# A change to a kernel

A Trainium2 kernel in raw Bass. Each change is traced through the code before it is run; then its result is given, and at the end why.

## The inputs

The reference program's inputs, by name, type and shape:

~~~text
x: float32 [625, 512]
src: int32 [10000]
dst: int32 [10000]
edge_type_3: int32 [10000]
edge_weight1: float32 [10000, 1]
node_type_3: int32 [625]
L0_gnn_W_rel: float32 [3, 512, 512]
L0_gnn_b_rel: float32 [3, 512]
L0_gnn_W_self: float32 [3, 512, 512]
L0_gnn_b_self: float32 [3, 512]
L1_gnn_W_l: float32 [3, 512, 512]
L1_gnn_W_r: float32 [3, 512, 512]
L1_gnn_b: float32 [3, 512]
L1_gnn_ln_g: float32 [3, 512]
L1_gnn_ln_b: float32 [3, 512]
L2_gnn_eps: float32 [4]
L2_gnn_We: float32 [4, 1, 512]
L2_gnn_be: float32 [4, 512]
L2_gnn_W1: float32 [4, 512, 512]
L2_gnn_b1: float32 [4, 512]
L2_gnn_gamma: float32 [4, 512]
L2_gnn_beta: float32 [4, 512]
L2_gnn_W2: float32 [4, 512, 512]
L2_gnn_b2: float32 [4, 512]
L3_gnn_W_l: float32 [512, 512]
L3_gnn_W_r: float32 [512, 512]
L3_gnn_b: float32 [512]
~~~

## The kernel

This version passes the check below. Parts that the changes do not touch are left out, as marked.

~~~python
from contextlib import ExitStack
import numpy as np
import concourse.bass as bass
from concourse import mybir
ALU = mybir.AluOpType
ACT = mybir.ActivationFunctionType
AX_X = mybir.AxisListType.X
F32 = mybir.dt.float32
BF16 = mybir.dt.bfloat16
F32R = mybir.dt.float32r
I32 = mybir.dt.int32
P = 128
N = 625
D = 512
E = 10000
NT = -(-N // P)
NP = NT * P
KT = D // P
EP = 125
EC = E // EP
R = N // NT
ND = R + 1
C2 = N + 1
HC = (312, 314)
NB = NT * NT
TE = (E + NB * (P - 1)) // P
SG = 10
NSG = EC // SG
CG = 17
NCG = TE // CG
GR = 13
MR = 3
NREC = 4
PK = 5
NW = -(-TE // PK)
NREL = 3
NL1 = 3
NL2 = 4
ZR = 5
SR = 6
HI, LO = 0, 1
THREE = ((HI, HI), (HI, LO), (LO, HI))
LN_EPS = 1e-5
RBANK = (5, 6, 0, 1, 2, 3, 4, 5, 6, 0, 1, 2, 3, 4, 5)
FIRST = (1, 2, 4, 6, 8)
SECOND = (3, 5, 7, 9, 10)
HJOBS = ((0, 0), (1, 0), (0, 1), (1, 1), (2, 0), (2, 1), (3, 0), (3, 1))
HBANKS = (0, 1, 2, 3, 4, 7, 5, 6)
KGROUPS = ((0,), (1,), (2, 3))
WSRC = (0, 1, 2, 3, 4, 5, 7, 6, 9, 8, 11, 10, 12, 13, 14, 15, 16, 17, 18, 19, 21, 20)
B_REL, B_SELF, B1, B2, B3, WE, BE = 0, 3, 6, 9, 13, 14, 18
NROW = 22
LCH = 8
LW = TE * P // LCH
SMALL = 11
APAD = -(-NT * N // 8) * 8
# ... lines 57 to 59 left out
    def __init__(self, eng, sem):
        self.eng, self.sem, self.n = eng, sem, 0
    def link(self, ins):
        self.n += 1
        ins.then_inc(self.sem, 1)
        self.eng.wait_ge(self.sem, self.n)
def build(nc, x, src, dst, etype, ew, ntype, weights, b_rel, b_self, b1_l1, ln_g, ln_b,
          eps, we, be, cols, b2, b3, out):
    rw_d = nc.dram_tensor("rows_split", (2, NROW, D), F32).ap()
    xr_d = nc.dram_tensor("rel_rows", (NREL * N, D), F32).ap()
    sl_d = nc.dram_tensor("edge_src_rows", (1, TE * P), F32).ap()
    wl_d = nc.dram_tensor("edge_w_rows", (2, TE * P), F32).ap()
    with ExitStack() as ctx:
        def sb(name, shape, dt=F32):
            return ctx.enter_context(nc.sbuf_tensor(name, shape, dt))
        def sem(name):
            return ctx.enter_context(nc.semaphore(name))
        def region(name, nbytes):
            ctx.enter_context(nc.sbuf_tensor(name, [P, nbytes // 4], F32))
            return nc.sbuf_base - nbytes
        def at(base, off, name, shape, dt=F32):
            return nc.alloc_sbuf_tensor_at(name, shape, dt, offset=base + off)
        B = sb("block_in", [P, NT, D])
        X = sb("x_cur", [P, NT, D])
        H = sb("work", [P, NT, D])
        W = [sb(f"w{i}", [P, 2, KT, D], F32R) for i in range(2)]
        WS = sb("w_stage", [P, KT, D])
        z_at = region("z_region", ZR * 2 * D * 4)
        XT = at(z_at, 0, "xT", [P, 2, KT, C2], F32R)
        Z = at(z_at, 0, "z_parts", [P, ZR, 2, D], F32R)
        g_at = region("g_region", 2 * NT * D * 4)
        XS = at(g_at, 0, "x_parts", [P, 2, NT, D], F32R)
        GT = XS[:, :, :, :].rearrange("p a n d -> p (a n d)")[:, 0:2 * KT * C2]\
            .rearrange("p (a k n) -> p a k n", a=2, k=KT)
        small = [g_at]
        def early(name, shape, dt=F32):
            n = 4
            for s in shape[1:]:
                n *= s
            a = small[0]
            small[0] += -(-n // 32) * 32
            return nc.alloc_sbuf_tensor_at(name, shape, dt, offset=a)
# ... lines 102 to 136 left out
        AT = at(a_at, 0, "adjT", [P, 2, APAD], F32R)[:, :, 0:NT * N].rearrange("p a (s n) -> p a s n", s=NT)
        SD = at(a_at, 0, "onehot_dst_b", [P, 2, CG, P], BF16)
        TC = at(a_at, APAD * 4, "counts", [P, NT, N])
        YB = at(a_at, 0, "rel_rows_out", [P, 2 * NT, D])
        l_at = region("l_region", TE * P * 4)
        L = at(l_at, 0, "gather_lhs", [P, TE, P], F32R)
        L1 = L[:, :, :].rearrange("p t e -> p (t e)").rearrange("p (c w) -> p c w", c=LCH)
        L0 = L1.bitcast(F32)
        SS = at(l_at, 0, "onehot_src_b", [P, 2, CG, P], BF16)
        G = [at(l_at, 8704 + 2048 * i, f"gathered{i}", [P, D]) for i in range(GR)]
        M = at(l_at, 8704 + 2048 * GR, "gathered_parts", [P, MR, 2, D], F32R)
        OHL = at(l_at, 0, "slot_low", [EP, 2, SG, P], F32R)
        EQ = at(l_at, 10240, "slot_high", [EP, 2, SG, TE])
        RH = [at(l_at, 18432 + 16384 * i, f"slot_recs{i}", [EP, SG, NREC, TE], F32R) for i in range(2)]
        oh = at(l_at, 34816, "oh", [EP, NB, EC])
        run = at(l_at, 42816, "run", [EP, NB, EC])
        S = sb("onehot_dst", [P, SR, ND], F32R)
        BREL = at(g_at, 14336, "b_rel_parts", [2, NREL, D], F32R)
        BSELF = at(g_at, 14336, "b_self_parts", [NREL, 2, D], F32R)
        BIAS = sb("bias_parts", [2, 2, D], F32R)
        r_at = region("row_region", 2 * D * 4)
        ROW = at(r_at, 0, "ln_rows", [P, 2, D])
        TYP = at(r_at, 0, "type_onehot", [NREL, N], F32R)
        RW = ROW[0:NROW, 0, :]
        RWH = H[0:NROW, 0, :].bitcast(F32R)
        RWL = H[0:NROW, 1, :].bitcast(F32R)
        slf = sb("slf", [P, TE])
        rowi = sb("rowi", [P, TE], I32)
        dlf = sb("dlf", [P, TE])
        wt = sb("wt", [P, TE])
# ... lines 167 to 189 left out
        HR = H[:, :, :].rearrange("p t d -> p (t d)")[:, 0:KT * C2].rearrange("p (k n) -> p k n", k=KT)
        ps = ctx.enter_context(nc.psum_tensor("ps", [P, 8, D], F32))
# ... lines 192 to 232 left out
        xr_out = sem("rel_rows_stored")
        gath = [sem(f"gathered{i}_in") for i in range(GR)]
        m_hi = sem("m_hi")
        s0_made = sem("s0_made")
# ... lines 237 to 243 left out
        self_done = sem("self_done")
        self_out = sem("self_out")
        y_done = sem("y_done")
        y_hi = sem("y_hi")
        y_out = sem("y_out")
        bself_in = sem("b_self_in")
        bias_in = [sem(f"bias{i}_in") for i in range(2)]
        row_in = sem("ln_rows_in")
        tr_done = sem("tr_done")
        tr_hi = sem("tr_hi")
        tr_out = sem("tr_out")
        deg_done = sem("deg_done")
        deg_made = sem("deg_made")
        an_made = sem("an_made")
        at_hi = sem("at_hi")
        at_made = sem("at_made")
        o_done = sem("o_done")
        ln_var = sem("ln_var")
        ln_sd = sem("ln_sd")
        x_made = sem("x_made")
        b_made = sem("b_made")
        sum_made = sem("sum_made")
        xs_hi = sem("xs_hi")
        xs_made = sem("xs_made")
        xs_rows = sem("xs_rows_in")
        x_added = sem("x_added")
        gat_done = sem("gather_done")
        z_hi = sem("z_hi")
        z_made = sem("z_made")
        z_free = sem("z_free")
        s_made = sem("s_made")
        acc_done = sem("acc_done")
        g_made = sem("g_made")
        ht_done = sem("ht_done")
        ht_raw = sem("ht_raw")
        bn_var = sem("bn_var")
        bn_sd = sem("bn_sd")
        ht_norm = sem("ht_norm")
        ht_hi = sem("ht_hi")
        ht_out = sem("ht_out")
        w2_done = sem("w2_done")
        sg_in = sem("sg_in")
        sg_out = sem("sg_out")
        o_made = sem("o_made")
        o_out = sem("o_out")
        dve_step = sem("dve_step")
        pool_step = sem("pool_step")
        TR_L1 = [NT + NT * l for l in range(NL1)]
        TR_L2 = [NT + NT * NL1 + NT * l for l in range(NL2)]
        TR_L3 = NT + NT * NL1 + NT * NL2
        Y_L1 = [NT * l for l in range(NL1 + 1)]
        XM_L1 = [NT * l for l in range(NL1)]
        XM_L3 = NT * (NL1 + 1)
        WJ_L1 = [6, 8, 10, 20]
        WJ_L2 = [12 + 2 * l for l in range(NL2)]
        TR_MEAN = [*TR_L1, TR_L3]
        XM_MEAN = [*XM_L1, XM_L3]
        TCB = TC[:, :, :].rearrange("p s (d n) -> p (s d) n", n=R)
        PIECES = [min(4, NB - 4 * k) for k in range(7)]
        def counted(k):
            return ps[:, k, :].rearrange("p (b n) -> p b n", n=P)[:, 0:PIECES[k], 0:R]
        def columns(bank):
            return ps[:, bank, 0:KT * R].rearrange("p (k m) -> p k m", m=R)
        block = ctx.enter_context(nc.Block())
        def wpieces(j):
            return KT * (j + 1)
        @block.sync
        def _(sp):
            def w_load(j):
                if j:
                    sp.wait_ge(w_split, wpieces(j - 1))
                sp.dma_start(WS[:, :, :], weights[WSRC[j]].rearrange("(k p) n -> p k n", p=P)).then_inc(ws_in, 16)
            def bias_load(k, row):
                sp.dma_start(BIAS[:, k % 2, :].bitcast(F32), rw_d[:, row, :]).then_inc(bias_in[k % 2], 16)
            def ln_load(l):
                for i, r in ((0, ln_g), (1, ln_b)):
                    sp.dma_start(ROW[:, i, :], r[l:l + 1, :].broadcast_to([P, D])).then_inc(row_in, 16)
            def xs_row_load(l):
                for a in (HI, LO):
                    for q, row in ((R, WE + l), (R + 1, WE + l), (R + 2, BE + l)):
                        sp.dma_start(XS[q:q + 1, a, :, :].bitcast(F32),
                                     rw_d[a:a + 1, row:row + 1, :].broadcast_to([1, NT, D])).then_inc(xs_rows, 16)
            for t, d in ((e_src, src), (e_dst, dst), (e_typ, etype), (e_w, ew)):
                sp.dma_start(t[:, :], d).then_inc(edges_in, 16)
            r0 = 0
            for r, k in ((b_rel, NREL), (b_self, NREL), (b1_l1, NL1), (b2, NL2), (b3, 1), (we, NL2), (be, NL2)):
                sp.dma_start(ROW[r0:r0 + k, 0, :], r[0:k, :]).then_inc(rows_in, 16)
                r0 += k
            for n in range(NT):
                sp.dma_start(B[0:R, n, :], x[n * R:(n + 1) * R, :]).then_inc(x_in, 16)
            w_load(0)
            for n in range(NT):
                q = n * R
                while q < (n + 1) * R:
                    e = min((n + 1) * R, (q // P + 1) * P)
                    sp.dma_start(nti[q - n * R:e - n * R, n:n + 1], ntype[q % P:q % P + e - q, q // P:q // P + 1],
                                 allow_slow_non_contiguous=True).then_inc(small_in, 16)
                    q = e
            sp.dma_start(eps1[:, :], eps.broadcast_to([P, NL2])).then_inc(small_in, 16)
            sp.dma_start(colt[:, :, :, :], cols).then_inc(small_in, 16)
            sp.wait_ge(rows_split, 1)
            sp.dma_start(rw_d[HI, :, :], RWH.bitcast(F32)).then_inc(rows_out, 16)
            sp.dma_start(rw_d[LO, :, :], RWL.bitcast(F32)).then_inc(rows_out, 16)
            sp.wait_ge(rows_out, 32)
            sp.dma_start(BREL[:, :, :].bitcast(F32), rw_d[:, B_REL:B_REL + NREL, :]).then_inc(brel_in, 16)
            w_load(1)
            w_load(2)
            def rel_rows(q):
                rows = YB[0:R, q, :] if q < 2 * NT else X[0:R, q - 2 * NT, :]
                sp.wait_ge(yb_out, q + 1)
                sp.dma_start(xr_d[q * R:(q + 1) * R, :], rows).then_inc(xr_out, 16)
            for q in range(NREL * NT):
                rel_rows(q)
            sp.dma_start(BSELF[:, :, :].bitcast(F32), rw_d[:, B_SELF:B_SELF + NREL, :].rearrange("a r d -> r a d"))\
                .then_inc(bself_in, 16)
            w_load(3)
            w_load(4)
            sp.wait_ge(rec_low, 1)
            sp.dma_start(sl_d.rearrange("o (t e) -> (o t) e", e=P), tr_sl[:, :]).then_inc(rec_out, 16)
            sp.dma_start(wl_d.rearrange("a (t e) -> t a e", e=P), tr_w[:, :, :].bitcast(F32)).then_inc(rec_out, 16)
            w_load(5)
            w_load(6)
            w_load(7)
            sp.wait_ge(agg_done, NT)
            for k in range(2):
                bias_load(k, B1 + k)
            ln_load(0)
            xs_row_load(0)
            w_load(8)
            sp.wait_ge(rec_out, 32)
            sp.wait_ge(m_free, TE)
            for c in range(LCH):
                sp.dma_start(L0[:, c, :], sl_d[:, c * LW:(c + 1) * LW].broadcast_to([P, LW])).then_inc(l_raw, 16)
            w_load(9)
            sp.wait_ge(x_made, XM_L1[1] + NT)
            ln_load(1)
            bias_load(2, B1 + 2)
            w_load(10)
            w_load(11)
            sp.wait_ge(x_made, XM_L1[2] + NT)
            ln_load(2)
            bias_load(3, B2)
            w_load(12)
            for c in range(LCH):
                sp.wait_ge(l_set, c + 1)
                sp.dma_start(L0[R:R + 2, c, :], wl_d[:, c * LW:(c + 1) * LW]).then_inc(l_rows, 16)
            w_load(13)
            for l in range(NL2):
                w_load(14 + 2 * l)
                if l == 0:
                    sp.wait_ge(o_done, NT * NL1)
                else:
                    sp.wait_ge(w2_done, NT * l)
                bias_load(4 + l, B2 + l + 1 if l < NL2 - 1 else B3)
                if l < NL2 - 1:
                    sp.wait_ge(ht_done, 8 * (l + 1))
                    xs_row_load(l + 1)
                w_load(15 + 2 * l)
            for n in range(NT):
                sp.wait_ge(o_made, n + 1)
                sp.dma_start(out[n * R:(n + 1) * R, :], H[0:R, n, :]).then_inc(o_out, 16)
            sp.wait_ge(o_out, 16 * NT)
        @block.gpsimd
        def _(gp):
            chain = Chain(gp, pool)
            link = chain.link
            gp.memset(tri[:, :], 1.0).then_inc(tri0, 1)
            gp.memset(ident[:, :], 0.0).then_inc(tri0, 1)
            gp.memset(pone[:, :], 1.0).then_inc(tri0, 1)
            gp.memset(ones[:, :], 1.0).then_inc(consts, 1)
            gp.memset(onef[:, :], 1.0).then_inc(consts, 1)
            gp.iota(iota_b[:, :], [[1, NB]], base=0, channel_multiplier=0,
                    allow_small_or_imprecise_dtypes=True).then_inc(consts, 1)
            gp.wait_ge(tri0, 3)
            gp.affine_select(out=tri[:, :], in_=tri[:, :], compare_op=ALU.is_gt, fill=0.0, base=0,
                             pattern=[[1, P]], channel_multiplier=-1).then_inc(consts, 1)
            gp.affine_select(out=ident[:, :], in_=ident[:, :], compare_op=ALU.not_equal, fill=1.0, base=0,
                             pattern=[[-1, P]], channel_multiplier=1).then_inc(consts, 1)
            gp.affine_select(out=pone[:, :], in_=pone[:, :], compare_op=ALU.is_ge, fill=0.0, base=-(R + 2),
                             pattern=[[0, 1]], channel_multiplier=1).then_inc(consts, 1)
            gp.iota(iota_t[:, :], [[1, TE]], base=0, channel_multiplier=0,
                    allow_small_or_imprecise_dtypes=True).then_inc(consts, 1)
            gp.iota(iota1[:, :], [[1, P]], base=0, channel_multiplier=0,
                    allow_small_or_imprecise_dtypes=True).then_inc(consts, 1)
            gp.iota(iotar[:, :], [[1, P]], base=1, channel_multiplier=0,
                    allow_small_or_imprecise_dtypes=True).then_inc(consts, 1)
            gp.iota(pidx[:, :], [[0, 1]], base=1, channel_multiplier=1,
                    allow_small_or_imprecise_dtypes=True).then_inc(consts, 1)
            def w_low(j, k):
                gp.wait_ge(w_hi, KT * j + k + 1)
                gp.tensor_tensor(W[j % 2][:, LO, k, :], WS[:, k, :], W[j % 2][:, HI, k, :].bitcast(F32),
                                 ALU.subtract).then_inc(w_split, 1)
            def w_lows(j):
                for k in range(KT):
                    w_low(j, k)
            gp.wait_ge(rec_made, 1)
            gp.wait_ge(xr_out, 16 * NREL * NT)
            for t in range(TE):
                if t >= GR:
                    gp.wait_ge(m_made, t - GR + 1)
                gp.indirect_dma_start(G[t % GR][:, :], None, xr_d,
                                      bass.IndirectOffsetOnAxis(ap=rowi[:, t:t + 1], axis=0)).then_inc(gath[t % GR], 16)
            for j in range(7, 12):
                w_lows(j)
            for n in range(NT):
                gp.wait_ge(x_made, XM_L1[2] + n + 1)
                gp.wait_ge(b_made, n + 1)
                gp.tensor_tensor(B[0:R, n, :], X[0:R, n, :], B[0:R, n, :], ALU.add).then_inc(sum_made, 1)
            w_lows(12)
            w_lows(13)
            def dst_onehot(g):
                if g >= SR:
                    gp.wait_ge(z_free, g - SR + 1)
                t = g % TE
                gp.tensor_scalar(S[:, g % SR, 0:R], iota1[:, 1:R + 1], dlf[:, t:t + 1], None,
                                 ALU.is_equal).then_inc(s_made, 1)
            for l in range(NL2):
                for t in range(TE):
                    dst_onehot(l * TE + t)
                    if l and t == SR - 1:
                        for n in range(NT):
                            gp.wait_ge(xs_made, l * NT + n + 1)
                            gp.tensor_tensor(X[0:R, n, :], XS[0:R, HI, n, :].bitcast(F32),
                                             XS[0:R, LO, n, :].bitcast(F32), ALU.add).then_inc(x_added, 1)
                    if l and t in W1_LOW:
                        w_low(12 + 2 * l, W1_LOW.index(t))
                    if l and t in W2_LOW:
                        w_low(13 + 2 * l, W2_LOW.index(t))
            w_lows(20)
            w_lows(21)
        @block.tensor
        def _(pe):
            def transposes(bank, rows):
                for k in range(KT):
                    mm = pe.transpose(ps[:, bank, k * R:(k + 1) * R], rows[:, k * P:(k + 1) * P], ident[0:R, 0:R])
                mm.then_inc(tr_done, 1)
            def natural(bank, lt, w, n, first=True, last=True):
                for k in range(KT):
                    for a, b in THREE:
                        mm = pe.matmul(ps[0:R, bank, :], lt[:, a, k, n * R:(n + 1) * R], w[:, b, k, :],
                                       start=first and k == 0 and (a, b) == THREE[0],
                                       stop=last and k == KT - 1 and (a, b) == THREE[-1])
                return mm
            def zeros(bank, open_, rows=P):
                return pe.matmul(ps[0:rows, bank, :], zero[:, 0:rows], zero[:, :], start=open_, stop=not open_)
            def word(which, i):
                reg = words[i % 2]
                pe.reg_load(reg, packed[0:1, which, i:i + 1])
                return pe.snap(reg)
            def field(w, shift, mask, top):
                return nc.s_assert_within(pe.snap((w >> shift) & mask), 0, top,
                                          skip_runtime_bounds_check_because="packed on the chip from bucket numbers")
            words = [pe.alloc_register(f"tile_word{i}") for i in range(2)]
            def bias(bank, k):
                return pe.matmul(ps[0:R, bank, :], one2[:, 0:R], BIAS[:, k % 2, :], start=True, stop=False)
            pe.wait_ge(consts, 10)
            pe.wait_ge(tot_made, 1)
            pe.matmul(ps[:, 7, 0:NB], tri[:, :], run[:, :, EC - 1], start=True, stop=True)
            pe.matmul(ps[:, 7, NB:2 * NB], ones[:, :], run[:, :, EC - 1], start=True, stop=True).then_inc(pre_made, 1)
            for n in range(NT):
                pe.wait_ge(x_in, 16 * NT)
                transposes(n, B[0:R, n, :])
            def rel_tile(r, n):
                if n == 0:
                    pe.wait_ge(w_split, wpieces(r))
                q = NT * r + n
                bank = RBANK[q]
                if r == 0:
                    pe.wait_ge(tr_out, n + 1 if n < 2 else NT)
                if q >= 7:
                    pe.wait_ge(yb_out, q - 6)
                natural(bank, XT, W[r % 2], n, last=False)
                if r == 0 and n == 0:
                    pe.wait_ge(brel_in, 16)
                pe.matmul(ps[0:R, bank, :], one2[:, 0:R], BREL[:, r, :], start=False, stop=True).then_inc(y_done, 1)
            def slot_group(g):
                pe.wait_ge(so_val, g + 1)
                pe.wait_ge(so_w, g + 1)
                for c in range(SG):
                    mm = pe.matmul(ps[:, 7, 0:NREC * TE], OHL[:, g % 2, c, :],
                                   RH[g % 2][:, c, :, :].rearrange("p a t -> p (a t)"),
                                   start=g == 0 and c == 0, stop=g == NSG - 1 and c == SG - 1)
                mm.then_inc(so_used, 1)
            def self_tile(t, n, bank):
                natural(bank, XT, W[(NREL + t) % 2], n).then_inc(self_done, 1)
            for r in range(2):
                for n in range(NT):
                    rel_tile(r, n)
            slot_group(0)
            slot_group(1)
            pe.wait_ge(yb_out, 9)
            pe.wait_ge(bt_made, 1)
            pe.transpose(ps[0:1, 6, 0:P], bt[:, 0:1], ident[:, :])
            pe.transpose(ps[0:1, 6, P:2 * P], bt[:, 1:2], ident[:, :]).then_inc(bt_tr, 1)
            for n in range(NT):
                rel_tile(2, n)
                if n < NT - 1:
                    slot_group(2 + n)
            slot_group(6)
            slot_group(7)
            pe.wait_ge(typ_made, 1)
            pe.wait_ge(yb_out, 14)
            for n in range(NT):
                mm = pe.transpose(ps[0:NREL, 4, n * R:(n + 1) * R] if n < 4 else ps[0:NREL, 3, 0:R],
                                  maskc[0:R, n, :], ident[0:R, 0:R])
            mm.then_inc(typ_tr, 1)
            pe.wait_ge(rec_made, 1)
            pe.transpose(ps[0:TE, 7, 0:P], slf[:, :], ident[:, :])
            pe.transpose(ps[0:TE, 7, P:2 * P], wt[:, :], ident[:, :]).then_inc(rec_tr, 1)
            pe.wait_ge(yb_out, NREL * NT)
            pe.wait_ge(words_made, 1)
            for b in (0, 1, 2, 5, 6, 3, 4):
                if b == 3:
                    pe.wait_ge(typ_out, 1)
                zeros(b, True)
            for g in range(NCG):
                pe.wait_ge(cnt_made, g + 1)
                for k in range(CG):
                    t = g * CG + k
                    if t % PK == 0:
                        wd = word(0, t // PK)
                    b = field(wd, 6 * (t % PK), 31, NB - 1)
                    mm = pe.matmul(psf[:, bass.ds(b * P, P)], SS[:, g % 2, k, :], SD[:, g % 2, k, :],
                                   start=False, stop=False, skip_group_check=True)
                mm.then_inc(c_used, 1)
            for b in range(7):
                mm = zeros(b, False)
            mm.then_inc(c_done, 1)
            FILL = [(t, n) for t in range(NREL) for n in range(NT)]
            def fill(i):
                t, n = FILL[i]
                if n == 0:
                    pe.wait_ge(w_split, wpieces(NREL + t))
                if i >= 3:
                    pe.wait_ge(self_out, i - 2)
                self_tile(t, n, 5 + i % 3)
            pe.wait_ge(rec_low, 1)
            pe.wait_ge(c_out, 7)
            for b in range(NT):
                zeros(b, True, R)
            fill(0)
            fill(1)
            done = 2
            for t in range(TE):
                if t % PK == 0:
                    wd = word(1, t // PK)
                d = field(wd, 6 * (t % PK), 7, NT - 1)
                pe.wait_ge(s0_made, t + 1)
                pe.wait_ge(m_made, t + 1)
                for a in (HI, LO):
                    mm = pe.matmul(ps[0:R, d, :], S[:, t % SR, 0:R], M[:, t % MR, a, :],
                                   start=False, stop=False, skip_group_check=True)
                mm.then_inc(m_free, 1)
                if t % 7 == 6 and done < len(FILL):
                    fill(done)
                    done += 1
            for i in range(done, len(FILL)):
                fill(i)
            pe.wait_ge(bself_in, 16)
            for n in range(NT):
                for a in (HI, LO):
                    mm = pe.matmul(ps[0:R, n, :], TYP[:, n * R:(n + 1) * R], BSELF[:, a, :],
                                   start=False, stop=a == LO)
                mm.then_inc(agg_done, 1)
            pe.wait_ge(c_out, 7)
            pe.wait_ge(self_out, NREL * NT)
            for h in range(2):
                for s in range(NT):
                    mm = pe.matmul(ps[:, 6 + h, 0:313 - h], onef[0:R, :], TC[0:R, s, 313 * h:313 + 312 * h],
                                   start=s == 0, stop=s == NT - 1)
            mm.then_inc(deg_done, 1)
            def x_tile(l, n):
                pe.wait_ge(x_made, XM_MEAN[l] + n + 1)
                transposes(n, X[0:R, n, :])
            def y_tile(l, n):
                if n == 0:
                    pe.wait_ge(w_split, wpieces(WJ_L1[l]))
                pe.wait_ge(tr_out, TR_MEAN[l] + n + 1)
                if l == 0 and n in (1, 2):
                    pe.wait_ge(deg_made, 1)
                if n >= 3:
                    pe.wait_ge(y_out, Y_L1[l] + n - 2)
                natural(5 + n % 3, XT, W[0], n).then_inc(y_done, 1)
            def z_tile(l, n):
                k = l if l < NL1 else NL1 + NL2
                if n == 0:
                    pe.wait_ge(w_split, wpieces(WJ_L1[l] + 1))
                    pe.wait_ge(bias_in[k % 2], 16 * (k // 2 + 1))
                bias(n, k)
                mm = natural(n, XT, W[1], n, first=False, last=False)
                if n == NT - 1:
                    mm.then_inc(z_done, 1)
            def mean_tile(l, n):
                if n == 0:
                    pe.wait_ge(y_out, Y_L1[l] + NT)
                    if l == 0:
                        pe.wait_ge(at_made, NT)
                for s in range(NT):
                    for a, b in THREE:
                        mm = pe.matmul(ps[0:R, n, :], AT[0:R, a, s, n * R:(n + 1) * R], XS[0:R, b, s, :],
                                       start=False, stop=s == NT - 1 and (a, b) == THREE[-1])
                mm.then_inc(o_done, 1)
# ... lines 646 to 665 left out
            for l in range(NL2):
                pe.wait_ge(xs_made, NT * (l + 1))
                pe.wait_ge(xs_rows, 96 * (l + 1))
                for t in range(TE + 3):
                    if t < TE:
# ... lines 671 to 676 left out
                        for a in (HI, LO):
                            mm = pe.matmul(ps[:, 5 + t % 3, :], L[:, t, :], XS[:, a, bass.ds(s, 1), :],
                                           start=a == HI, stop=a == LO)
                        mm.then_inc(gat_done, 1)
# ... lines 681 to 730 left out
        def _(act):
            def tr_high(bank, to, n, count):
                act.wait_ge(tr_done, count)
                nc.scalar.copy(to[:, HI, :, n * R:(n + 1) * R], columns(bank)).then_inc(tr_hi, 1)
            def w_high(j, k):
                act.wait_ge(ws_in, 16 * (j + 1))
                nc.scalar.copy(W[j % 2][:, HI, k, :], WS[:, k, :]).then_inc(w_hi, 1)
            def w_highs(j):
                for k in range(KT):
                    w_high(j, k)
            def root(n, count):
                act.wait_ge(ln_var, count)
                nc.scalar.activation(sd[0:R, n:n + 1], mv[0:R, n, 1:2], ACT.Sqrt, bias=epst[0:R, 0:1])\
                    .then_inc(ln_sd, 1)
            def normal(to, rows, n, count, made):
                act.wait_ge(ln_ready, count)
                nc.scalar.activation(to, rows, ACT.Identity, bias=nmr[0:R, n:n + 1], scale=rstd[0:R, n:n + 1])\
                    .then_inc(made, 1)
            def y_high(bank, n, count):
                act.wait_ge(y_done, NREL * NT + count)
                nc.scalar.copy(XS[0:R, HI, n, :], ps[0:R, bank, :]).then_inc(y_hi, 1)
# ... lines 752 to 758 left out
            def rel_copy(r, n):
                q = NT * r + n
                act.wait_ge(y_done, q + 1)
                to = YB[0:R, q, :] if r < 2 else X[0:R, n, :]
                nc.scalar.copy(to, ps[0:R, RBANK[q], :]).then_inc(yb_out, 1)
            def slot_weights(g):
                act.wait_ge(so_made, g + 1)
                for a in (HI, LO):
                    for c in range(SG):
                        ins = nc.scalar.activation(RH[g % 2][:, c, 2 + a, :], EQ[:, g % 2, c, :], ACT.Copy,
                                                   scale=wparts[:, a, g * SG + c:g * SG + c + 1].bitcast(F32))
                ins.then_inc(so_w, 1)
# ... lines 771 to 801 left out
            for t in range(TE):
                act.wait_ge(gath[t % GR], 16 * (t // GR + 1))
                if t >= MR:
                    act.wait_ge(m_free, t - MR + 1)
                nc.scalar.copy(M[:, t % MR, HI, :], G[t % GR][:, :]).then_inc(m_hi, 1)
                if t == 28:
                    act.wait_ge(self_done, NT)
# ... lines 809 to 823 left out
            def mean_parts(l):
                y_high(5, 0, Y_L1[l] + 1)
                tr_high(3, XT, 3, TR_MEAN[l] + 4)
                y_high(6, 1, Y_L1[l] + 2)
                tr_high(4, XT, 4, TR_MEAN[l] + 5)
                y_high(7, 2, Y_L1[l] + 3)
                y_high(5, 3, Y_L1[l] + 4)
                y_high(6, 4, Y_L1[l] + 5)
# ... lines 832 to 880 left out
                def root_h(o):
                    act.wait_ge(bn_var, l * KT + o + 1)
                    nc.scalar.activation(sd[:, o:o + 1], mv[:, o, 1:2], ACT.Sqrt, bias=epst[:, 0:1])\
                        .then_inc(bn_sd, 1)
                def h_high(o):
                    act.wait_ge(ht_norm, l * KT + o + 1)
                    nc.scalar.activation(XT[:, HI, o, :], HR[:, o, :], ACT.Relu).then_inc(ht_hi, 1)
# ... lines 888 to 919 left out
        def _(v):
# ... lines 921 to 952 left out
            def tr_low(bank, to, n, count):
                v.wait_ge(tr_hi, count)
                v.tensor_tensor(to[:, LO, :, n * R:(n + 1) * R], columns(bank),
                                to[:, HI, :, n * R:(n + 1) * R].bitcast(F32), ALU.subtract).then_inc(tr_out, 1)
            def w_low(j, k):
                v.wait_ge(w_hi, KT * j + k + 1)
                v.tensor_tensor(W[j % 2][:, LO, k, :], WS[:, k, :], W[j % 2][:, HI, k, :].bitcast(F32),
                                ALU.subtract).then_inc(w_split, 1)
            def w_lows(j):
                for k in range(KT):
                    w_low(j, k)
# ... lines 964 to 1001 left out
            def self_sum(i):
                t, n = divmod(i, NT)
                v.wait_ge(self_done, i + 1)
                if t == 0:
                    ins = v.tensor_scalar(H[0:R, n, :], ps[0:R, 5 + i % 3, :], maskc[0:R, n, 0:1], None, ALU.mult)
                else:
                    v.wait_ge(self_out, i - NT + 1)
                    ins = v.scalar_tensor_tensor(out=H[0:R, n, :], in0=ps[0:R, 5 + i % 3, :],
                                                 scalar=maskc[0:R, n, t:t + 1], in1=H[0:R, n, :],
                                                 op0=ALU.mult, op1=ALU.add)
                ins.then_inc(self_out, 1)
# ... lines 1013 to 1050 left out
            link(v.scalar_tensor_tensor(out=rowf[:, :], in0=rowf[:, :], scalar=float(R), in1=slf[:, :],
                                        op0=ALU.mult, op1=ALU.add))
            v.tensor_scalar(rowi[:, :], rowf[:, :], -1.0, 0.0, ALU.add, ALU.max)
            link(v.tensor_copy(wt[:, :], ps[:, 7, 2 * TE:3 * TE]))
            v.tensor_tensor(wt[:, :], wt[:, :], ps[:, 7, 3 * TE:4 * TE], ALU.add).then_inc(rec_made, 1)
            def count_onehots(g):
                if g == 0:
                    v.wait_ge(xr_out, 16 * NREL * NT)
                if g >= 2:
                    v.wait_ge(c_used, g - 1)
                for to, of in ((SS, slf), (SD, dlf)):
                    ins = v.tensor_tensor(to[:, g % 2, :, :], iotar[:, :].unsqueeze(1).broadcast_to([P, CG, P]),
                                          of[:, g * CG:(g + 1) * CG].unsqueeze(2).broadcast_to([P, CG, P]),
                                          ALU.is_equal)
                ins.then_inc(cnt_made, 1)
# ... lines 1066 to 1075 left out
            for t in range(TE):
# ... lines 1077 to 1080 left out
                v.wait_ge(m_hi, t + 1)
                v.tensor_tensor(M[:, t % MR, LO, :], G[t % GR][:, :], M[:, t % MR, HI, :].bitcast(F32),
                                ALU.subtract).then_inc(m_made, 1)
                if t % 7 == 2 and 9 <= t < 100:
# ... lines 1085 to 1089 left out
            def stats(rows, n):
                link(v.bn_stats(st[0:R, n, 0, :], rows))
                v.bn_aggr(mv[0:R, n, :], st[0:R, n, 0, :]).then_inc(ln_var, 1)
            def normed(to, rows, n, count):
                v.wait_ge(ln_sd, count)
                link(v.reciprocal(rstd[0:R, n:n + 1], sd[0:R, n:n + 1]))
                return v.tensor_scalar(to, rows, mv[0:R, n, 0:1], rstd[0:R, n:n + 1], ALU.subtract, ALU.mult)
            def y_low(bank, n, count):
                v.wait_ge(y_hi, count)
                v.tensor_tensor(XS[0:R, LO, n, :], ps[0:R, bank, :], XS[0:R, HI, n, :].bitcast(F32),
                                ALU.subtract).then_inc(y_out, 1)
            def scale(n, count):
                v.wait_ge(ln_sd, count)
                link(v.reciprocal(rstd[0:R, n:n + 1], sd[0:R, n:n + 1]))
                v.scalar_tensor_tensor(out=nmr[0:R, n:n + 1], in0=mv[0:R, n, 0:1], scalar=-1.0, in1=rstd[0:R, n:n + 1],
                                       op0=ALU.mult, op1=ALU.mult).then_inc(ln_ready, 1)
# ... lines 1106 to 1137 left out
            def set_lhs(c):
                v.tensor_scalar(L1[:, c, :], L0[:, c, :], pidx[:, 0:1], pone[:, 0:1], ALU.is_equal,
                                ALU.max).then_inc(l_set, 1)
            def affine_mult(l, n):
                v.wait_ge(h_made, NT * l + n + 1)
                link(v.tensor_tensor(H[0:R, n, :], H[0:R, n, :], ROW[0:R, 0, :], ALU.mult))
# ... lines 1144 to 1199 left out
                def g_tile(n):
                    v.wait_ge(acc_done, l * NT + n + 1)
                    v.scalar_tensor_tensor(out=H[0:R, n, :], in0=X[0:R, n, :], scalar=eps1[0:R, l:l + 1],
                                           in1=ps[0:R, n, :], op0=ALU.mult, op1=ALU.add).then_inc(g_made, 1)
# ... lines 1204 to 1208 left out
                def h_stats(o, h):
                    v.wait_ge(ht_raw, 8 * l + HJOBS.index((o, h)) + 1)
                    link(v.bn_stats(st[:, o, h, :], HR[:, o, 0:HC[0]] if h == 0 else HR[:, o, HC[0]:N]))
                def h_norm(o):
                    v.wait_ge(bn_sd, l * KT + o + 1)
                    link(v.reciprocal(rstd[:, o:o + 1], sd[:, o:o + 1]))
                    link(v.tensor_tensor(sc[:, 0, o:o + 1], rstd[:, o:o + 1], colt[:, 1, l, o:o + 1], ALU.mult))
                    link(v.tensor_tensor(msc[:, o:o + 1], mv[:, o, 0:1], sc[:, 0, o:o + 1], ALU.mult))
                    link(v.tensor_tensor(sc[:, 1, o:o + 1], colt[:, 2, l, o:o + 1], msc[:, o:o + 1], ALU.subtract))
                    v.tensor_scalar(HR[:, o, :], HR[:, o, :], sc[:, 0, o:o + 1], sc[:, 1, o:o + 1], ALU.mult,
                                    ALU.add).then_inc(ht_norm, 1)
                def h_low(o):
                    v.wait_ge(ht_hi, l * KT + o + 1)
                    v.scalar_tensor_tensor(out=XT[:, LO, o, :], in0=HR[:, o, :], scalar=0.0,
                                           in1=XT[:, HI, o, :].bitcast(F32), op0=ALU.max,
                                           op1=ALU.subtract).then_inc(ht_out, 1)
# ... lines 1225 to 1261 left out
def kernel(**inputs):
# ... lines 1263 to 1266 left out
    cols = np.stack([a["L2_gnn_" + c].reshape(NL2, KT, P).transpose(2, 0, 1) for c in ("b1", "gamma", "beta")],
                    axis=1)
    again = lambda r: np.concatenate([r, r[:1]])
    pairs = [(a["L1_gnn_W_r"][i].T, a["L1_gnn_W_l"][i].T) for i in range(NL1)]
# ... lines 1271 to 1284 left out
    for name, v in given.items():
        arrays[f"in_{name}"] = np.ascontiguousarray(v)
        args.append(nc.dram_tensor(f"in_{name}", v.shape, mybir.dt.from_np(v.dtype), kind="ExternalInput").ap())
    args.append(nc.dram_tensor("out_0", (N, D), F32, kind="ExternalOutput").ap())
# ... lines 1289 to 1291 left out
~~~

## The check

Each version is built for the chip and then run in the instruction-level simulator with its race detector on. The run must end, and the outputs must be finite and agree with the reference within bounds. A version can fail by a data race, a semaphore race, a deadlock, NaN or inf, wrong values, a read of memory that it has not written, or a refusal by the build. The simulator fills memory that was never written with NaN and refuses most reads of bytes that still belong to an earlier tile.

## Change 1, to the kernel above

~~~diff
--- before.py
+++ after.py
@@ -442,7 +442,7 @@
                 if t >= GR:
                     gp.wait_ge(m_made, t - GR + 1)
                 gp.indirect_dma_start(G[t % GR][:, :], None, xr_d,
-                                      bass.IndirectOffsetOnAxis(ap=rowi[:, t:t + 1], axis=0)).then_inc(gath[t % GR], 16)
+                                      bass.IndirectOffsetOnAxis(ap=rowi[:, t:t + 1], axis=0), compute_op=ALU.add).then_inc(gath[t % GR], 16)
             for j in range(7, 12):
                 w_lows(j)
             for n in range(NT):
~~~

### Trace

1. The diff has one hunk. The GpSimd `indirect_dma_start` that gathers rows of `xr_d` into `G[t % GR]` gains `compute_op=ALU.add`. It touches the destinations `G[0..12]` (each [128, 512] fp32), the source `xr_d`, the index column `rowi[:, t:t + 1]` and the semaphores `gath[t % GR]`. Shapes, waits and increments are unchanged.

2. Constants: NT = 5, NB = 25, TE = (10000 + 25·127) // 128 = 13175 // 128 = 102, GR = 13, MR = 3, CG = 17.

3. Is the operand legal? The Trainium skill, "DMA: Bandwidth & Descriptors", ties accumulation during a DMA to the GpSimd queue, and this DMA is issued by `gp`. Both sides are F32, the destination is SBUF, and there is no transpose. The page's warning on repeated indices concerns destination indices. Here the index sits on the source, and each destination element is named once. For a gather the printed lines give no ground for a refusal.

4. What changes in the access? The same page says an accumulating DMA reads its destination and writes it later. So trip t computes G[t % 13] = old bytes + gathered rows. Each trip now reads the slot, where it used to overwrite it.

5. Who writes `G[i]` under its own name before that read? In the printed lines the only writer is this DMA. `nc.scalar.copy(M[:, t % MR, HI, :], G[t % GR][:, :])` and `v.tensor_tensor(M[:, t % MR, LO, :], G[t % GR][:, :], ...)` only read it. No printed memset covers `G`. Parts of the Scalar and Vector programs, `slot_onehots` among them, are left out, and nothing is assumed about them.

6. What do the bytes hold on trips 0 to 12? `G[i]` starts at 8704 + 2048·i in `l_region` and the last slot ends at 35328. Among the aliases in that region are:
   - `SS`: 0 to 8704 (2·17·128·2 bytes), clear of `G`.
   - `OHL`: 0 to 10240.
   - `EQ`: 10240 to 18400.
   - `RH[0]`: 18432 to 34752.
   - `RH[1]` and `oh`: from 34816.

   All of these except `SS` have EP = 125 partitions.
   - t = 0: `G[0]` spans 8704 to 10752, over the tail of `OHL` and the head of `EQ`.
   - t = 4: `G[4]` spans 16896 to 18944, over `EQ`, the gap 18400 to 18432 and `RH[0]`.
   - t = 12: `G[12]` spans 33280 to 35328, over `RH[0]`, the gap 34752 to 34816 and `RH[1]`.

   On partitions 0 to 124 the bytes belong to earlier tensors.

7. What about partitions 125 to 127? `G` has P = 128 partitions. The 128-partition tensors over these bytes are `L` and its views `L0` and `L1`. The load of `L0` stands behind `sp.wait_ge(m_free, TE)`, which follows every gather. `M` begins at 35328, past `G`. So at t = 0, partitions 125 to 127 of `G[0]` have no printed writer, and the accumulate reads never-written memory. The simulator fills such bytes with NaN, and NaN plus a gathered row stays NaN. If the read is allowed, `nc.scalar.copy` meets the NaN in `G[0]`.

8. Does the new read race? For t < 13 the issue follows `gp.wait_ge(rec_made, 1)` and `gp.wait_ge(xr_out, 16 * NREL * NT)`, which is 240. `rec_made` is raised by an instruction that reads `ps[:, 7, 3 * TE:4 * TE]`, the result of the slot groups that consume `OHL` and `RH`. The wait linking them to the last `so_used` lies in omitted lines. The new read is part of the same DMA, on the same bytes, as the write, so any order that covers the write against earlier writers covers the read too.

9. Slot reuse. At t = 13 the wait is `m_made` ≥ 1, raised by the Vector op that waited for `m_hi` ≥ 1. That came from the Scalar copy, which waited for `gath[0]` ≥ 16. Both readers and the earlier DMA are therefore complete. At t = 50 the slot is 11, the wait is `m_made` ≥ 38 (trip 37, slot 11), and Scalar waits for `gath[11]` ≥ 64. At t = 101 the slot is 10, the wait is `m_made` ≥ 89, and `gath[10]` reaches 128. Each slot has one DMA in flight, so the semaphore counts hold and neither a hang nor a semaphore race arises.

10. Values on later trips. Trip 13 adds its rows onto trip 0's contents. Trip 101 holds the sum of trips 10, 23, …, 101 plus the initial bytes. Even with zeroed slots, every trip from 13 on would feed wrong messages to the aggregation.

11. Weighing. Three faults are certain on every schedule. In order, they are the read of unwritten and foreign bytes in `G[0]` at t = 0, the NaN that follows from it, and the wrong sums from t = 13. The stop is expected at the first, since the destination read meets bytes never written under `gathered0`. If the simulator lets an accumulate read its destination unchecked, NaN would be reported instead. The forecast is a failure by a read of unwritten memory.

Verdict before the run: it reads memory that it has not written, or goes out of bounds (chance of passing: 2 in 100).

### Result

The version read memory that it had not written, or went out of bounds.

~~~text
RuntimeError: Attempt to read data for sbuf tensor gathered0_91 (id: 58) accessed memory that's potentially conflicting with
  - slot_low_105 (line 81, 
~~~

## Trying a fix

Step 6 (t = 0) found it: `gathered0_91` (id 58) is `G[0]`, `slot_low_105` is `OHL`, whose tail covers bytes 8704 to 10240; the text is cut after "line 81,". Each trip needs its slot zeroed and finished after the existing waits, which also mends step 10's sums.

~~~diff
--- before.py
+++ after.py
@@ -233,4 +233,5 @@
         xr_out = sem("rel_rows_stored")
         gath = [sem(f"gathered{i}_in") for i in range(GR)]
+        g_zero = sem("g_zero")
         m_hi = sem("m_hi")
         s0_made = sem("s0_made")
@@ -442,4 +443,6 @@
                 if t >= GR:
                     gp.wait_ge(m_made, t - GR + 1)
+                gp.memset(G[t % GR][:, :], 0.0).then_inc(g_zero, 1)
+                gp.wait_ge(g_zero, t + 1)
                 gp.indirect_dma_start(G[t % GR][:, :], None, xr_d,
                                       bass.IndirectOffsetOnAxis(ap=rowi[:, t:t + 1], axis=0), compute_op=ALU.add).then_inc(gath[t % GR], 16)
~~~

The memset writes all 128 partitions of the slot under its own name, behind the waits that already guarded the DMA, and `g_zero` reaching t + 1 holds the DMA until it lands. Every trip then adds onto zero. The wait counts only earlier memsets, so no cycle arises. The remaining risks are one more semaphore, an order in left-out lines that covered the DMA but not a Pool write, and the accumulate's own handling; they look small. Chance of passing: 88 in 100.

The patched version passed the check.

The pass confirms that zeroing each slot before its accumulate, with `g_zero` holding the DMA until the memset is done, removes the refusal, since the accumulate now reads bytes that the memset wrote under the slot's own name, and keeps `compute_op=ALU.add`; the version was not run on a chip. The patch cures the fault at the loop's only gather. It gives up issuing the gathers with no wait on Pool work in between. The forecast left open an order in left-out lines; the race detector found none missing in this run.

## Why change 1 failed

The Trainium skill, "DMA: Bandwidth & Descriptors", states that an accumulating DMA reads its destination and writes it later. That rule decides the case, since it turns the slot's old bytes into an input.

The same aliasing stands in the passing kernel, where the plain gather wrote `G` before any read of it and so needed no earlier write.

A chip would be harmed too (not run): stale bytes, and from t = 13 earlier rows, would be added into the gathered rows.

The trace in hindsight. Steps 4 to 6 decided it. The message names the overlap of step 6, not the unwritten partitions 125 to 127 of step 7.

One sentence of step 6 is too wide: "On partitions 0 to 124 the bytes belong to earlier tensors". The gaps 18400 to 18432 (32 bytes) and 34752 to 34816 (64 bytes) lie, among the printed tensors other than `G`, only under `L`, which is loaded later.

The result settles step 11's doubt, since the simulator checks an accumulate's destination read, and step 3's, since the build accepted `compute_op`. Step 5 covered printed writers only. So "the accumulate reads never-written memory" in step 7, and the NaN that step 11 counts among the faults "certain on every schedule", go further than the printed lines allow; the run stopped before it could show either. Step 8 left the `so_used` wait to omitted lines; the patched version passed with a memset behind the same waits, which agrees with an order that covers the slot's earlier users.

To carry over. When a DMA gains `compute_op=ALU.add`, its destination becomes an input: find the write that sets those bytes under that tensor's name, and the wait for it, before the first trip and, unless the trips are meant to be summed, before each reuse of the slot, above all where the tensor aliases others in a shared region.
